# A change to a kernel

A Trainium2 kernel in raw Bass. Each change is traced through the code before it is run; then its result is given, and at the end why.

## The inputs

From the reference program:

~~~python
kernel_name = 'mk_vit_tower_d1_tok_img1024_r4_e6463e'
~~~

The reference program's inputs, by name, type and shape:

~~~text
x: float32 [16, 256, 256, 1]
L0_tok_Wa: float32 [1024, 1]
L0_tok_ba: float32 [1]
L0_tok_Wd1: float32 [3072, 3]
L0_tok_bd1: float32 [3]
L0_tok_Wd2: float32 [12288, 3]
L0_tok_bd2: float32 [3]
L0_tok_Wd3: float32 [49152, 3]
L0_tok_bd3: float32 [3]
L0_attn_Wq: float32 [256, 256]
L0_attn_Wk: float32 [256, 256]
L0_attn_Wv: float32 [256, 256]
L0_attn_Wo: float32 [256, 256]
L0_ffn_wf: float32 [256, 256]
L0_ffn_uf: float32 [256, 256]
L0_ffn_bf: float32 [256]
L0_ffn_wi: float32 [256, 256]
L0_ffn_ui: float32 [256, 256]
L0_ffn_bi: float32 [256]
L0_ffn_wc: float32 [256, 256]
L0_ffn_uc: float32 [256, 256]
L0_ffn_bc: float32 [256]
L0_ffn_wo: float32 [256, 256]
L0_ffn_uo: float32 [256, 256]
L0_ffn_bo: float32 [256]
L0_ffn_in_c: float32 [256]
~~~

## The kernel

This version passes the check below. Parts that the changes do not touch are left out, as marked.

~~~python
from contextlib import ExitStack
import numpy as np
# ... lines 3 to 8 stand in the diff
AX_X = mybir.AxisListType.X
P = 128
IMAGES = 16
S = 256
D = 256
HEADS = 16
DH = D // HEADS
TILES = S // P
KT = D // P
IMG = TILES * D
# ... lines 19 to 23 left out
QK_ROWS = len(Q_BLOCKS) * DH
# ... lines 25 to 28 left out
XW = BR * BC
# ... lines 30 to 33 left out
GROUPS = 4
LOGITS = 3 * GROUPS
# ... lines 36 to 42 stand in the diff
PV_GROUPS = 4
JOBS = ["XT1", "MT", "Q", "K", "WO", "V", "SUM", "XT2", "F", "I", "G", "X"]
JOB_BANK = {"XT1": 0, "MT": 1, "Q": 0, "K": 1, "WO": 0, "V": 1, "SUM": 0, "XT2": 1, "F": 0, "I": 1, "G": 0, "X": 1}
# ... lines 46 to 48 left out
HALF_AT = {"F": 0, "X": 1}
# ... lines 50 to 59 left out
    bank = JOB_BANK[job]
# ... lines 61 to 69 left out
        self.par = t % 2
        looped = k is not None
        self.front = looped or t < IMAGES
        self.middle = looped or 1 <= t <= IMAGES
        self.back = looped or t >= 2
        self.pair = looped or t // 2 + 1 < PAIRS
        self.next_front = looped or t + 1 < IMAGES
    def has(self, job):
        if job == "SUM":
            return self.pair and self.par == 0
        if job == "MT":
            return self.middle
        return self.front if job in FRONT else self.back
    def at(self, count):
        if self.k is None:
            return count(self.t)
        return self.k * (count(self.t + 2) - count(self.t)) + count(self.t)
def wait(eng, sem, slot, count):
    if slot.k is None and count(slot.t) <= 0:
        return
    assert count(slot.t) > 0
    eng.wait_ge(sem, slot.at(count))
def all_slots(eng, body):
    for t in range(FIRST_LOOPED):
        body(Slot(t))
    with eng.Fori(0, LOOPS) as k:
        for s in range(2):
# ... lines 97 to 103 stand in the diff
            return ctx.enter_context(nc.sbuf_tensor(name, shape, dt))
        def ps(name, shape):
# ... lines 106 to 114 stand in the diff
        k_parts = sb("k_parts", [P, 3, 2, S], BF16)
# ... lines 116 to 128 stand in the diff
        neg_max = sb("neg_max", [P, TILES, HEADS])
        neg_max_parts = sb("neg_max_parts", [P, TILES, MAX_PARTS, HEADS], BF16)
        max_rows = sb("max_rows", [MAX_PARTS * HEADS, S], BF16)
# ... lines 132 to 159 left out
        neg_half = sb("neg_half", [P, TILES])
        eps = sb("eps", [P, TILES])
        spare = sb("spare", [P, 1])
        stage = ps("stage", [P, 2, 512])
        s1 = ps("s1", [P, 2, 512])
        s2 = ps("s2", [P, 2, 512])
        pv = ps("pv", [P, 2, 2, S])
        consts_set = sem("consts_set")
        pool_set = sem("pool_set")
        pads_set = sem("pads_set")
        dve_set = sem("dve_set")
        tok_in = sem("tok_in")
        tokw_in = sem("tokw_in")
# ... lines 173 to 178 stand in the diff
        dots_done = sem("dots_done")
        tok_small = sem("tok_small")
# ... lines 181 to 184 left out
        stage_emptied = [sem("stage_emptied0"), sem("stage_emptied1")]
# ... lines 186 to 193 left out
        pv_done, inv_ready, attn_ready = sem("pv_done"), sem("inv_ready"), sem("attn_ready")
# ... lines 195 to 203 left out
        pre_ready, tanh_ready = sem("pre_ready"), sem("tanh_ready")
        out_even, out_odd = sem("out_even"), sem("out_odd")
        stored = sem("stored")
        block = ctx.enter_context(nc.Block())
        def full(eng, slot, job):
            wait(eng, stage_full[JOB_BANK[job]], slot, lambda t: jobs_before(t, job) + 1)
        def emptied(eng, slot, job):
# ... lines 211 to 219 stand in the diff
            src, n = tok_x, XW
            for lv in range(1, LEVELS + 1):
# ... lines 222 to 226 left out
                eng.tensor_tensor(tok_t[:, 0:h], even[:, 0], even[:, 1], ALU.add).then_inc(tok_step, 1)
# ... lines 228 to 230 left out
                dst = tok_c[lv]
# ... lines 232 to 301 left out
        def tok_softmax(eng, slot):
# ... lines 303 to 311 left out
            eng.tensor_tensor(band_w[:, :], tok_exp[:, :], band_s[:, :], ALU.mult).then_inc(tok_small, 1)
        def tok_sum_matmul(eng):
            eng.matmul(bank("SUM")[:, 0:LOGITS], same_image[:, :], dots[:, :], start=True, stop=True)\
               .then_inc(stage_full[JOB_BANK["SUM"]], 1)
        LN = [(bn1, mv1, ln1, xn1), (bn2, mv2, ln2, xn2)]
# ... lines 317 to 323 stand in the diff
            last.then_inc(bn_done[which], 1)
            wait(eng, bn_done[which], slot, LN_COUNT[which])
            eng.memset(spare[:, :], 0.0)
            for i in range(TILES):
                last = eng.bn_aggr(mv[:, i, :], bn[:, i, :])
            last.then_inc(mv_done[which], 1)
        def ln_rstd(eng, slot, which):
            _, mv, ln, _ = LN[which]
            wait(eng, mv_done[which], slot, LN_COUNT[which])
            eng.tensor_tensor(ln[:, 0, :], mv[:, :, 1], eps[:, :], ALU.add).then_inc(eps_done[which], 1)
            wait(eng, eps_done[which], slot, LN_COUNT[which])
            eng.tensor_tensor(ln[:, 1, :], ln[:, 0, :], neg_half[:, :], ALU.pow).then_inc(rstd_done[which], 1)
        def ln_shift(eng, slot, which):
            _, mv, ln, _ = LN[which]
            wait(eng, rstd_done[which], slot, LN_COUNT[which])
            eng.scalar_tensor_tensor(out=ln[:, 2, :], in0=mv[:, :, 0], scalar=-1.0, in1=ln[:, 1, :],
# ... lines 340 to 346 stand in the diff
                                      bias=ln[:, 2, i:i + 1])
            last.then_inc(xn_ready[which], 1)
        BEFORE_FIRST = Slot(-1)
        def store_pair(sp, p_value):
            sp.dma_start(scratch[bass.ds(p_value, 1)].rearrange("o p x -> (o p) x"), tok_x[:, :]).then_inc(rec_out, 16)
        def load_hidden(sp, p_value, first_image):
            pair = scratch[bass.ds(p_value, 1)].rearrange("o (i b ch) (r c) -> (o i) b r ch c", i=2, ch=2, c=BC)
# ... lines 354 to 360 stand in the diff
        HIDDEN_DMAS = 2 * TILES * 2 * 16
        @block.sync
        def _(sp):
            sp.dma_start(tok_x[:, :], x[0]).then_inc(tok_in, 16)
            sp.dma_start(tok_weights[:, :], tok_w).then_inc(tokw_in, 16)
# ... lines 366 to 378 stand in the diff
                    pixels = x[p_value] if slot.k is None else x[bass.ds(p_value, 1)].rearrange("o p x -> (o p) x")
                    sp.dma_start(tok_x[:, :], pixels).then_inc(tok_in, 16)
                if slot.middle:
# ... lines 382 to 384 left out
                if slot.front:
                    for ready, sem_, parts, stack, blocks in ((q3_ready, q_stacked, q_parts, q_stack, Q_BLOCKS),
                                                              (k3_ready, k_stacked, k_parts, k_stack, K_BLOCKS)):
                        wait(sp, ready, slot, lambda t: t + 1)
# ... lines 389 to 407 stand in the diff
            pool.memset(ident[:, :], 0.0).then_inc(pool_set, 1)
# ... lines 409 to 412 left out
            for m in (ident, ident_b):
                pool.affine_select(out=m[:, :], in_=m[:, :], compare_op=ALU.not_equal, fill=1.0, base=0,
                                   pattern=[[-1, P]], channel_multiplier=1).then_inc(consts_set, 1)
            pool.affine_select(out=mask_qk[:, :], in_=mask_qk[:, :], compare_op=ALU.is_ge, fill=MASKED, base=0,
                               pattern=[[-1, P]], channel_multiplier=1).then_inc(consts_set, 1)
# ... lines 418 to 429 stand in the diff
                    wait(pool, tok_in, slot, lambda t: 16 * (t // 2 + 2))
                    tok_forward(pool, slot)
                if slot.pair and slot.par == 1:
                    small_wait(pool, slot, SMALL)
                    tok_backward(pool, slot)
                if slot.back:
                    ln_rstd(pool, slot, 1)
# ... lines 437 to 449 stand in the diff
                for job in JOBS:
# ... lines 451 to 458 stand in the diff
                            act.copy(q_parts[:, 0], bank(job).rearrange("p (m t) -> p m t", m=2)).then_inc(q1_ready, 1)
                        elif job == "K":
                            full(act, slot, job)
                            wait(act, k_stacked, slot, lambda t: 96 * t)
                            act.copy(k_parts[:, 0], bank(job).rearrange("p (m t) -> p m t", m=2)).then_inc(k1_ready, 1)
                            emptied(act, slot, "Q")
# ... lines 465 to 471 stand in the diff
                                last = act.copy(v_pad[:, slot.par, i, :, 0:4:3, :], src[:, i])
                            last.then_inc(stage_emptied[JOB_BANK[job]], 1)
# ... lines 474 to 481 stand in the diff
                            wait(act, c_ready, slot, lambda t: t - 1)
                            for m in range(KT):
                                last = act.activation(gate[:, g, m, :], bank(job)[:, m * S:(m + 1) * S], ACT.Tanh,
                                                      scale=0.5 if job in "FI" else 1.0, bias=gate_b[:, g, m:m + 1])
# ... lines 486 to 492 stand in the diff
                            rows = bank(job)[0:MAX_PARTS * HEADS, :].bitcast(BF16)[:, 0:S]
                            act.copy(max_rows[:, :], rows).then_inc(stage_emptied[JOB_BANK[job]], 1)
                    if job == "WO" and slot.front:
                        emptied(act, slot, "K")
# ... lines 497 to 502 stand in the diff
                        if n % 3 == 0:
                            wait(act, pv_done, slot, lambda t: PV_GROUPS * (t - 1) + n // 3 - 1)
                        wait(act, s2_full, slot, lambda t: S2_BANKS * (t - 1) + n + 1)
                        act.activation(probs[:, n % PROB_RING, :], s2[:, n % 2, :], ACT.Exp, scale=SCALE)\
# ... lines 507 to 527 stand in the diff
            for g, lv in enumerate((3, 3, 2, 1)):
                dve.memset(logit_s[:, 3 * g:3 * g + 3], 0.5 ** lv)
                dve.memset(band_s[:, 3 * g:3 * g + 3], 0.25 ** lv)
            dve.memset(c2[:, :, :], 0.0).then_inc(c_half, 1)
            dve.wait_ge(tok_in, 16)
            tok_forward(dve, FIRST_PAIR)
# ... lines 534 to 540 stand in the diff
            dve.tensor_scalar(gate_b[:, 0:2, :], half_col[:, 0:2, :], 0.5, None, ALU.mult)
            dve.tensor_copy(gate_b[:, 2, :], half_col[:, 2, :]).then_inc(c_ready, 1)
            tok_softmax(dve, FIRST_PAIR)
# ... lines 544 to 550 stand in the diff
            def slot_dve(slot):
                if slot.middle:
# ... lines 553 to 555 left out
                    dve.tensor_tensor(neg_max_parts[:, :, 1, :], neg_max[:, :, :], neg_max_parts[:, :, 0, :],
                                      ALU.subtract).then_inc(max_parts_ready, 1)
                for job in JOBS:
# ... lines 559 to 565 stand in the diff
                        elif job == "Q":
                            wait(dve, q1_ready, slot, lambda t: t + 1)
                            dve.tensor_tensor(q_rest[:, :], bank(job), q_parts[:, 0].rearrange("p m t -> p (m t)"),
                                              ALU.subtract).then_inc(stage_emptied[JOB_BANK[job]], 1)
# ... lines 570 to 579 left out
                        elif job == "G":
# ... lines 581 to 584 left out
                            emptied(dve, slot, "G")
                            dve.scalar_tensor_tensor(out=i, in0=i, scalar=1.0, in1=g, op0=ALU.add, op1=ALU.mult)\
                               .then_inc(c_half, 1)
# ... lines 588 to 593 stand in the diff
                                          k_parts[:, 1].rearrange("p m t -> p (m t)"), ALU.subtract)\
                           .then_inc(k3_ready, 1)
                    if job == "V" and slot.has("SUM"):
# ... lines 597 to 604 left out
                    for n in S1_AT.get(job, ()) if slot.front else ():
                        wait(dve, s1_full, slot, lambda t: S1_BANKS * t + n + 1)
                        if n < 4:
                            src, dst = s1[:, n % 2, :].rearrange("p (h k) -> p h k", h=4), neg_max[:, 0, 4 * n:4 * n + 4]
                        else:
                            src = s1[:, n % 2, :].rearrange("p (h k) -> p h k", h=2)
                            dst = neg_max[:, 1, 2 * (n - 4):2 * (n - 4) + 2]
# ... lines 612 to 621 stand in the diff
            all_slots(dve, slot_dve)
            dve.wait_ge(stage_full[1], jobs_before(SLOTS - 1, "X") + 2)
            dve.tensor_tensor(cu[:, :, :], stage[:, 1, :].rearrange("p (i c) -> p i c", i=TILES),
                              bo_row[:, :].unsqueeze(1).to_broadcast([P, TILES, D]), ALU.add).then_inc(cu_ready, 1)
            dve.wait_ge(cu_ready, 1)
            dve.wait_ge(stage_emptied[1], jobs_before(SLOTS - 1, "X") + 1)
# ... lines 628 to 646 stand in the diff
            pe.wait_ge(dots_done, DOTS)
            tok_sum_matmul(pe)
            def begin(slot, job):
                wait(pe, stage_emptied[JOB_BANK[job]], slot, lambda t: jobs_before(t, job))
            def transposes(job, xn):
                out4 = bank(job).rearrange("p (k t) -> p k t", k=KT)
                for i in range(TILES):
                    for k in range(KT):
# ... lines 655 to 676 stand in the diff
                    wait(pe, attn_ready, slot, lambda t: 2 * (t - 1))
# ... lines 678 to 684 stand in the diff
                    transposes(job, xn1)
                elif job in "QK":
                    begin(slot, job)
# ... lines 688 to 698 stand in the diff
                    tok_sum_matmul(pe)
                elif job == "XT2":
# ... lines 701 to 703 left out
                elif job in "FIG":
                    begin(slot, job)
                    if job == "F":
# ... lines 707 to 716 stand in the diff
                    rows = bank(job)[0:MAX_PARTS * HEADS, :].bitcast(BF16)
                    for i in range(TILES):
                        last = pe.transpose(rows[:, i * P:(i + 1) * P],
                                            neg_max_parts[:, i].rearrange("p a h -> p (a h)"), ident_b[:, :])
                    last.then_inc(stage_full[JOB_BANK[job]], 1)
            def max_scores(slot, n):
# ... lines 723 to 726 left out
                dst = s1[:, n % 2, :]
# ... lines 728 to 732 left out
                for m, h in enumerate(heads):
                    last = pe.matmul(by_head[:, m, :], q_stack[0:QK_ROWS, slot.par, h, i * P:(i + 1) * P],
                                     k_stack[0:QK_ROWS, slot.par, h, 0:keys], start=False, stop=True,
                                     skip_group_check=True)
# ... lines 737 to 739 left out
            def group_heads(g):
                return [8 * (g // 2) + 2 * j + g % 2 for j in range(4)]
            def exp_scores(slot, n):
                g, part = divmod(n, 3)
                par = 1 - slot.par
# ... lines 745 to 751 stand in the diff
                by_head = s2[:, n % 2, :].rearrange("p (h q) -> p h q", q=queries)
                pe.matmul(by_head[:, :, 0:P], ident_b[:, :], mask_kq[:, :].unsqueeze(1).to_broadcast([P, len(heads), P]),
                          start=True, stop=False, skip_group_check=True)
                for m, h in enumerate(heads):
                    last = pe.matmul(by_head[:, m, :], k_stack[0:S2_ROWS, par, place(h), i * P:(i + 1) * P],
                                     q_stack[0:S2_ROWS, par, place(h), S - queries:S], start=False, stop=True,
                                     skip_group_check=True)
                last.then_inc(s2_full, 1)
            def times_v(slot, g):
                half, which = divmod(g, 2)
                par = 1 - slot.par
# ... lines 763 to 781 stand in the diff
                    if slot.has(job):
# ... lines 783 to 787 left out
                    if slot.middle and job in PV_AT:
                        times_v(slot, PV_AT[job])
# ... lines 790 to 804 stand in the diff
    for lv, name in ((1, "Wd3"), (2, "Wd2"), (3, "Wd1")):
        rows, cols = (S >> lv) // 32, (D >> lv) // 2
# ... lines 807 to 809 left out
    tok_w = np.concatenate(parts, axis=1)
    tok_w = np.concatenate([tok_w, tok_w], axis=0)
# ... lines 812 to 819 stand in the diff
    from concourse.bass_utils import run_bass_kernel_spmd
    nc = bacc.Bacc("TRN2", target_bir_lowering=False, num_devices=1)
    arrays = _lay_out(inputs)
# ... lines 823 to 828 stand in the diff
~~~

## The check

Each version is built for the chip and then run in the instruction-level simulator with its race detector on. The run must end, and the outputs must be finite and agree with the reference within bounds. A version can fail by a data race, a semaphore race, a deadlock, NaN or inf, wrong values, a read of memory that it has not written, or a refusal by the build. The simulator fills memory that was never written with NaN and refuses most reads of bytes that still belong to an earlier tile.

## Change 1, to the kernel above

~~~diff
--- before.py
+++ after.py
@@ -3,6 +3,7 @@
 import concourse.bass as bass
 from concourse import mybir
 F32 = mybir.dt.float32
+F32R = mybir.dt.float32r
 BF16 = mybir.dt.bfloat16
 ALU = mybir.AluOpType
 ACT = mybir.ActivationFunctionType
@@ -36,7 +37,9 @@
 W_OFF = {1: 0, 2: 9 * BAND[0], 3: 9 * (BAND[0] + BAND[1])}
 W_A = 9 * sum(BAND)
 W_ALL = W_A + BAND[2]
-WQ, WK, WV, WO, WF, WI, WC, WX, UF, UI, UC, UX = range(12)
+SPLIT = WQ, WK, WV, WF, WI, WC, WX = range(7)
+WHOLE = WO, UF, UI, UC, UX = range(5)
+RING = 8
 S1_BANKS = 12
 S2_BANKS = 12
 PROB_RING = 6
@@ -97,7 +100,7 @@
             body(Slot(FIRST_LOOPED + s, k))
     for t in range(FIRST_LOOPED + 2 * LOOPS, SLOTS):
         body(Slot(t))
-def build(nc, x, weights, tok_w, tok_b, col_b, bo, out, scratch):
+def build(nc, x, weights, tok_w, tok_b, col_b, bo, halves, out, scratch, spill):
     ctx = ExitStack()
     with ctx:
         def sb(name, shape, dt=F32):
@@ -106,9 +109,12 @@
             return ctx.enter_context(nc.psum_tensor(name, shape, F32))
         def sem(name):
             return ctx.enter_context(nc.semaphore(name))
-        hidden = sb("hidden", [P, IMAGES * IMG])
+        hidden = sb("hidden", [P, RING * IMG])
         xo = sb("xo", [P, IMAGES * IMG])
-        w_all = sb("w_all", [P, 12, KT, D])
+        w_hi = sb("w_hi", [P, len(SPLIT), KT, D], F32R)
+        w_lo = sb("w_lo", [P, len(SPLIT), KT, D], F32R)
+        w_all = sb("w_all", [P, len(WHOLE), KT, D])
+        w_raw = xo[:, RING * IMG:(RING + len(SPLIT)) * IMG].rearrange("p (w k c) -> p w k c", w=len(SPLIT), k=KT)
         q_stack = sb("q_stack", [P, 2, HEADS, S], BF16)
         k_stack = sb("k_stack", [P, 2, HEADS, S], BF16)
         q_parts = sb("q_parts", [P, 3, 2, S], BF16)
@@ -116,13 +122,18 @@
         q_rest = sb("q_rest", [P, 2 * S])
         k_rest = sb("k_rest", [P, 2 * S])
         v_pad = sb("v_pad", [P, 2, TILES, HEADS // 2, 4, DH])
-        ones_pad = sb("ones_pad", [P, 2, 2 * DH])
         xn1 = sb("xn1", [P, TILES, D])
         xn2 = sb("xn2", [P, TILES, D])
-        xt1 = sb("xt1", [P, KT, S])
-        xt2 = sb("xt2", [P, KT, S])
+        xt1 = [sb("xt1_hi", [P, KT, S], F32R), sb("xt1_lo", [P, KT, S], F32R)]
+        xt2 = [sb("xt2_hi", [P, KT, S], F32R), sb("xt2_lo", [P, KT, S], F32R)]
         probs = sb("probs", [P, PROB_RING, 512])
-        row_inv = sb("row_inv", [P, 2, S])
+        first_v = sb("first_v", [P, S])
+        second_sum = sb("second_sum", [P, S])
+        pair_v = sb("pair_v", [P, S])
+        row_sum = sb("row_sum", [P, S])
+        row_inv = sb("row_inv", [P, S])
+        side = sb("side", [P, 2])
+        low16, high16 = side[:, 0:1], side[:, 1:2]
         attn_t = sb("attn_t", [P, 2, S])
         gate = sb("gate", [P, 3, 2, S])
         c2 = sb("c2", [P, KT, S])
@@ -173,6 +184,12 @@
         small_in = sem("small_in")
         qkv_in = sem("qkv_in")
         rest_in = sem("rest_in")
+        ffn_in = sem("ffn_in")
+        w_hi_ready, w_lo_ready = sem("w_hi_ready"), sem("w_lo_ready")
+        xt_hi_ready = [sem("xt1_hi_ready"), sem("xt2_hi_ready")]
+        parts_ready, pair_ready, sum_ready, turned_ready = (sem(n) for n in ("parts_ready", "pair_ready", "sum_ready",
+                                                                             "turned_ready"))
+        spilled, reloaded = sem("spilled"), [sem("reloaded_even"), sem("reloaded_odd")]
         x_in = tok_in
         u_scaled = sem("u_scaled")
         tok_step = sem("tok_step")
@@ -211,9 +228,8 @@
             wait(eng, stage_emptied[JOB_BANK[job]], slot, lambda t: jobs_before(t, job) + 1)
         def bank(job):
             return stage[:, JOB_BANK[job], :]
-        def image(buf, slot, back):
-            return buf[:, bass.ds(slot.at(lambda t: (t - back) * IMG), IMG)] if slot.k is not None else \
-                buf[:, (slot.t - back) * IMG:(slot.t - back + 1) * IMG]
+        def residual(slot, back):
+            return hidden[:, bass.ds(slot.at(lambda t: t - back) % RING * IMG, IMG)]
         def tok_wait(eng, slot, n):
             wait(eng, tok_step, slot, lambda t: TOK_STEPS * (t // 2 + 1) + n)
         def tok_forward(eng, slot):
@@ -317,7 +333,7 @@
         LN_COUNT = [lambda t: t + 2, lambda t: t - 1]
         def ln_stats(eng, slot, which):
             bn, mv, _, _ = LN[which]
-            src = image(hidden, slot, -1 if which == 0 else 2).rearrange("p (i c) -> p i c", i=TILES)
+            src = residual(slot, -1 if which == 0 else 2).rearrange("p (i c) -> p i c", i=TILES)
             eng.memset(spare[:, :], 0.0)
             for i in range(TILES):
                 last = eng.bn_stats(bn[:, i, :], src[:, i, :])
@@ -340,7 +356,7 @@
                                      op0=ALU.mult, op1=ALU.mult).then_inc(shift_done[which], 1)
         def ln_apply(eng, slot, which):
             _, _, ln, xn = LN[which]
-            src = image(hidden, slot, -1 if which == 0 else 2).rearrange("p (i c) -> p i c", i=TILES)
+            src = residual(slot, -1 if which == 0 else 2).rearrange("p (i c) -> p i c", i=TILES)
             wait(eng, shift_done[which], slot, LN_COUNT[which])
             for i in range(TILES):
                 last = eng.activation(xn[:, i, :], src[:, i, :], ACT.Identity, scale=ln[:, 1, i:i + 1],
@@ -354,7 +370,7 @@
             for i in range(2):
                 for tile in range(TILES):
                     blocks = P // BR
-                    off = (first_image + i) * IMG + tile * D
+                    off = (first_image % RING + i) * IMG + tile * D
                     for ch in range(2):
                         sp.dma_start(hidden[:, bass.ds(off + ch * BC, BC)],
                                      pair[i, tile * blocks:(tile + 1) * blocks, :, ch, :]).then_inc(hidden_in, 16)
@@ -366,13 +382,15 @@
             sp.dma_start(logit_b[:, 0:1], tok_b[0:1].partition_broadcast(P)).then_inc(small_in, 16)
             sp.dma_start(logit_b[:, 3:LOGITS], tok_b[1:10].partition_broadcast(P)).then_inc(small_in, 16)
             sp.dma_start(half_col[:, :, :], col_b).then_inc(small_in, 16)
+            sp.dma_start(side[:, :], halves).then_inc(small_in, 16)
             sp.dma_start(bo_row[:, :], bo.partition_broadcast(P)).then_inc(small_in, 16)
-            sp.dma_start(w_all[:, WQ:WO, :, :], weights[:, WQ:WO]).then_inc(qkv_in, 16)
+            sp.dma_start(w_raw[:, WQ:WF], weights[:, WQ:WF]).then_inc(qkv_in, 16)
+            sp.dma_start(w_raw[:, WF:], weights[:, WF:len(SPLIT)]).then_inc(ffn_in, 16)
             sp.wait_ge(tok_step, TOK_STEPS)
             store_pair(sp, 0)
             sp.wait_ge(rec_out, 16)
             load_hidden(sp, 0, 0)
-            sp.dma_start(w_all[:, WO:12, :, :], weights[:, WO:12]).then_inc(rest_in, 16)
+            sp.dma_start(w_all[:, :, :, :], weights[:, len(SPLIT):]).then_inc(rest_in, 16)
             def slot_dmas(slot):
                 if slot.pair and slot.par == 0:
                     p_value = slot.at(lambda t: t // 2 + 1)
@@ -389,19 +407,38 @@
                         for b, part in enumerate(blocks):
                             sp.dma_start(stack[DH * b:DH * (b + 1), slot.par].rearrange("r h t -> r (h t)"),
                                          parts[:, part].rearrange("p m t -> p (m t)")).then_inc(sem_, 16)
+                if slot.back and (slot.k is not None or slot.t - 2 < RING):
+                    emptied(sp, slot, "WO")
+                    sp.dma_start(spill[bass.ds(slot.at(lambda t: t - 2), 1)].rearrange("o p x -> (o p) x"),
+                                 residual(slot, 2)).then_inc(spilled, 16)
                 if slot.pair and slot.par == 1:
+                    if slot.k is not None:
+                        wait(sp, spilled, slot, lambda t: 16 * (t - 1))
                     tok_wait(sp, slot, TOK_STEPS)
                     p_value = slot.at(lambda t: t // 2 + 1)
                     store_pair(sp, p_value)
                     wait(sp, rec_out, slot, lambda t: 16 * (t // 2 + 2))
                     load_hidden(sp, p_value, slot.at(lambda t: t + 1))
             all_slots(sp, slot_dmas)
-            with sp.Fori(0, IMAGES // 2) as k:
+            def store_image(k, s, ready):
+                sp.wait_ge(ready, k + 1)
+                sp.dma_start(out[bass.ds((2 * k + s + RING) % IMAGES, 1)].rearrange("o (i p) c -> p (o i) c", p=P),
+                             xo[:, bass.ds((2 * k + s + RING) % IMAGES * IMG, IMG)].rearrange("p (i c) -> p i c", i=TILES))\
+                  .then_inc(stored, 16)
+            def reload(k, s):
+                sp.dma_start(hidden[:, bass.ds((2 * k + s) * IMG, IMG)],
+                             spill[bass.ds(2 * k + s, 1)].rearrange("o p x -> (o p) x")).then_inc(reloaded[s], 16)
+            for s, ready in ((0, out_even), (1, out_odd)):
+                store_image(0, s, ready)
+                reload(0, s)
+            with sp.Fori(1, RING // 2) as k:
                 for s, ready in ((0, out_even), (1, out_odd)):
-                    sp.wait_ge(ready, k + 1)
-                    sp.dma_start(out[bass.ds(2 * k + s, 1)].rearrange("o (i p) c -> p (o i) c", p=P),
-                                 xo[:, bass.ds((2 * k + s) * IMG, IMG)].rearrange("p (i c) -> p i c", i=TILES))\
-                      .then_inc(stored, 16)
+                    store_image(k, s, ready)
+                    sp.wait_ge(reloaded[s], 16 * k)
+                    reload(k, s)
+            with sp.Fori(RING // 2, IMAGES // 2) as k:
+                for s, ready in ((0, out_even), (1, out_odd)):
+                    store_image(k, s, ready)
             sp.wait_ge(stored, 16 * IMAGES)
         @block.gpsimd
         def _(pool):
@@ -418,12 +455,17 @@
             pool.affine_select(out=mask_kq[:, :], in_=mask_kq[:, :], compare_op=ALU.is_ge, fill=MASKED, base=0,
                                pattern=[[1, P]], channel_multiplier=-1).then_inc(consts_set, 1)
             for par in range(2):
-                pool.memset(v_pad[:, par], 0.0).then_inc(pads_set, 1)
+                pool.memset(v_pad[:, par], 1.0).then_inc(pads_set, 1)
             pool.wait_ge(consts_set, 7)
-            pool.wait_ge(pads_set, 4)
+            pool.wait_ge(pads_set, 2)
             for par in range(2):
                 pool.memset(k_stack[QK_ROWS:S2_ROWS, par, :, :], 1.0).then_inc(pads_set, 1)
-            pool.wait_ge(pads_set, 6)
+            pool.wait_ge(pads_set, 4)
+            for first, end, arrived in ((WQ, WF, qkv_in), (WF, len(SPLIT), ffn_in)):
+                pool.wait_ge(arrived, 16)
+                for w in range(first, end):
+                    pool.wait_ge(w_hi_ready, w + 1)
+                    pool.tensor_tensor(w_lo[:, w], w_raw[:, w], w_hi[:, w], ALU.subtract).then_inc(w_lo_ready, 1)
             ln_rstd(pool, BEFORE_FIRST, 0)
             def slot_pool(slot):
                 if slot.pair and slot.par == 0:
@@ -437,13 +479,23 @@
                 if slot.next_front:
                     ln_rstd(pool, slot, 0)
             all_slots(pool, slot_pool)
-            with pool.Fori(0, IMAGES // 2) as k:
-                at = 2 * k * IMG
+            def finish_even(k):
+                xo_at = bass.ds((2 * k + RING) % IMAGES * IMG, IMG)
+                pool.tensor_tensor(xo[:, xo_at], xo[:, xo_at], hidden[:, bass.ds(2 * k % RING * IMG, IMG)], ALU.add)\
+                    .then_inc(out_even, 1)
+            with pool.Fori(0, RING // 2) as k:
                 pool.wait_ge(tanh_ready, 2 * k + 1)
-                pool.tensor_tensor(xo[:, bass.ds(at, IMG)], xo[:, bass.ds(at, IMG)], hidden[:, bass.ds(at, IMG)],
-                                   ALU.add).then_inc(out_even, 1)
+                finish_even(k)
+            with pool.Fori(RING // 2, IMAGES // 2) as k:
+                pool.wait_ge(reloaded[0], 16 * k + 16 - 8 * RING)
+                pool.wait_ge(tanh_ready, 2 * k + 1)
+                finish_even(k)
         @block.scalar
         def _(act):
+            for first, end, arrived in ((WQ, WF, qkv_in), (WF, len(SPLIT), ffn_in)):
+                act.wait_ge(arrived, 16)
+                for w in range(first, end):
+                    act.copy(w_hi[:, w], w_raw[:, w]).then_inc(w_hi_ready, 1)
             tok_exps(act, FIRST_PAIR)
             ln_apply(act, BEFORE_FIRST, 0)
             def slot_act(slot):
@@ -451,8 +503,8 @@
                     if slot.has(job):
                         if job == "XT1":
                             full(act, slot, job)
-                            act.copy(xt1[:, :, :], bank(job).rearrange("p (k t) -> p k t", k=KT))\
-                               .then_inc(stage_emptied[JOB_BANK[job]], 1)
+                            act.copy(xt1[0][:, :, :], bank(job).rearrange("p (k t) -> p k t", k=KT))\
+                               .then_inc(xt_hi_ready[0], 1)
                         elif job == "Q":
                             full(act, slot, job)
                             wait(act, q_stacked, slot, lambda t: 96 * t)
@@ -465,7 +517,7 @@
                             act.copy(q_parts[:, 1], q_rest[:, :].rearrange("p (m t) -> p m t", m=2)).then_inc(q2_ready, 1)
                         elif job == "V":
                             if slot.k is None and slot.t == 0:
-                                act.wait_ge(pads_set, 6)
+                                act.wait_ge(pads_set, 4)
                             full(act, slot, job)
                             src = bank(job).rearrange("p (i g s r) -> p i g s r", i=TILES, s=2, r=DH)
                             for i in range(TILES):
@@ -474,8 +526,8 @@
                         elif job == "XT2":
                             ln_apply(act, slot, 1)
                             full(act, slot, job)
-                            act.copy(xt2[:, :, :], bank(job).rearrange("p (k t) -> p k t", k=KT))\
-                               .then_inc(stage_emptied[JOB_BANK[job]], 1)
+                            act.copy(xt2[0][:, :, :], bank(job).rearrange("p (k t) -> p k t", k=KT))\
+                               .then_inc(xt_hi_ready[1], 1)
                         elif job in "FIG":
                             g = "FIG".index(job)
                             full(act, slot, job)
@@ -486,7 +538,7 @@
                             last.then_inc(stage_emptied[JOB_BANK[job]], 1)
                         elif job == "X":
                             full(act, slot, job)
-                            act.copy(image(xo, slot, 2), bank(job)).then_inc(stage_emptied[JOB_BANK[job]], 1)
+                            act.copy(xo[:, bass.ds(slot.at(lambda t: (t - 2) * IMG), IMG)], bank(job)).then_inc(stage_emptied[JOB_BANK[job]], 1)
                         elif job == "MT":
                             full(act, slot, job)
                             wait(act, max_stacked, slot, lambda t: 16 * (t - 1))
@@ -497,6 +549,13 @@
                         act.copy(k_parts[:, 1], k_rest[:, :].rearrange("p (m t) -> p m t", m=2)).then_inc(k2_ready, 1)
                     if job == "XT2" and slot.has("SUM"):
                         tok_exps(act, slot)
+                    if slot.middle and job in HALF_AT:
+                        half = HALF_AT[job]
+                        wait(act, pv_done, slot, lambda t: PV_GROUPS * (t - 1) + 2 * half + 2)
+                        wait(act, attn_ready, slot, lambda t: 2 * (t - 1) + half)
+                        act.activation(first_v[:, :], pv[:, half, 0], ACT.Copy, scale=low16)
+                        act.activation(second_sum[:, :], pv[:, half, 1], ACT.Copy, scale=low16)\
+                           .then_inc(parts_ready, 1)
                     if job == "G" and slot.next_front:
                         ln_apply(act, slot, 0)
                     for n in S2_AT.get(job, ()) if slot.middle else ():
@@ -507,21 +566,18 @@
                            .then_inc(probs_ready, 1)
             all_slots(act, slot_act)
             with act.Fori(0, IMAGES) as k:
+                at = bass.ds((k + RING) % IMAGES * IMG, IMG)
                 act.wait_ge(pre_ready, k + 1)
-                act.activation(xo[:, bass.ds(k * IMG, IMG)], xo[:, bass.ds(k * IMG, IMG)], ACT.Tanh)\
-                   .then_inc(tanh_ready, 1)
+                act.activation(xo[:, at], xo[:, at], ACT.Tanh).then_inc(tanh_ready, 1)
         @block.vector
         def _(dve):
             dve.memset(same_image[:, :], 0.0)
             dve.memset(eps[:, :], EPS)
-            dve.memset(neg_half[:, :], -0.5)
-            dve.memset(ones_pad[:, :, :], 0.0).then_inc(dve_set, 1)
+            dve.memset(spare[:, :], 0.0).then_inc(dve_set, 1)
             dve.wait_ge(dve_set, 1)
-            dve.memset(ones_pad[:, 0, 0:DH], 1.0)
-            dve.memset(ones_pad[:, 1, DH:2 * DH], 1.0).then_inc(pads_set, 2)
             for i in range(2):
                 dve.memset(same_image[64 * i:64 * (i + 1), 64 * i:64 * (i + 1)], 1.0).then_inc(consts_set, 1)
-            dve.memset(spare[:, :], 0.0).then_inc(consts_set, 1)
+            dve.memset(neg_half[:, :], -0.5).then_inc(consts_set, 1)
             dve.memset(dots[:, 0:3], 0.0)
             dve.memset(logit_b[:, 1:2], 0.0)
             dve.memset(logit_b[:, 2:3], MASKED)
@@ -534,7 +590,7 @@
             dve.wait_ge(tokw_in, 16)
             dve.wait_ge(c_half, 1)
             tok_dots(dve, FIRST_PAIR)
-            dve.wait_ge(small_in, 64)
+            dve.wait_ge(small_in, 80)
             tok_logits(dve, FIRST_PAIR)
             for m in range(KT):
                 dve.tensor_scalar(c2[:, m, :], c2[:, m, :], half_col[:, 3, m:m + 1], 2.0, ALU.add, ALU.mult)
@@ -544,7 +600,7 @@
             small_wait(dve, FIRST_PAIR, SMALL)
             tok_backward(dve, FIRST_PAIR)
             dve.wait_ge(rest_in, 16)
-            dve.tensor_scalar(w_all[:, UF:12, :, :], w_all[:, UF:12, :, :], 0.5, None, ALU.mult).then_inc(u_scaled, 1)
+            dve.tensor_scalar(w_all[:, UF:, :, :], w_all[:, UF:, :, :], 0.5, None, ALU.mult).then_inc(u_scaled, 1)
             dve.wait_ge(hidden_in, HIDDEN_DMAS)
             ln_stats(dve, BEFORE_FIRST, 0)
             ln_shift(dve, BEFORE_FIRST, 0)
@@ -559,7 +615,7 @@
                     if slot.has(job):
                         if job == "WO":
                             full(dve, slot, job)
-                            h = image(hidden, slot, 2)
+                            h = residual(slot, 2)
                             dve.tensor_tensor(h, h, bank(job), ALU.add).then_inc(stage_emptied[JOB_BANK[job]], 1)
                             emptied(dve, slot, job)
                             ln_stats(dve, slot, 1)
@@ -588,6 +644,12 @@
                             wait(dve, c_half, slot, lambda t: t)
                             dve.scalar_tensor_tensor(out=c, in0=f, scalar=0.5, in1=i, op0=ALU.mult, op1=ALU.add)\
                                .then_inc(c_ready, 1)
+                    if job in ("XT1", "XT2") and slot.has(job):
+                        n = int(job[2]) - 1
+                        xt = (xt1, xt2)[n]
+                        wait(dve, xt_hi_ready[n], slot, lambda t: t + 1 - 2 * n)
+                        dve.tensor_tensor(xt[1][:, :, :], bank(job).rearrange("p (k t) -> p k t", k=KT), xt[0][:, :, :],
+                                          ALU.subtract).then_inc(stage_emptied[JOB_BANK[job]], 1)
                     if job == "WO" and slot.front:
                         wait(dve, k2_ready, slot, lambda t: t + 1)
                         dve.tensor_tensor(k_parts[:, 2].rearrange("p m t -> p (m t)"), k_rest[:, :],
@@ -612,10 +674,20 @@
                         dve.tensor_reduce(dst, src, AX_X, ALU.max, negate=True).then_inc(s1_emptied, 1)
                     if slot.middle and job in HALF_AT:
                         half = HALF_AT[job]
-                        wait(dve, pv_done, slot, lambda t: PV_GROUPS * (t - 1) + 2 * half + 2)
-                        dve.reciprocal(row_inv[:, half], pv[:, half, 1]).then_inc(inv_ready, 1)
-                        wait(dve, inv_ready, slot, lambda t: 2 * (t - 1) + half + 1)
-                        dve.tensor_tensor(attn_t[:, half], pv[:, half, 0], row_inv[:, half], ALU.mult)\
+                        here = lambda t: 2 * (t - 1) + half + 1
+                        wait(dve, parts_ready, slot, here)
+                        dve.scalar_tensor_tensor(out=row_sum[:, :], in0=pv[:, half, 0], scalar=high16,
+                                                 in1=second_sum[:, :], op0=ALU.mult, op1=ALU.add).then_inc(sum_ready, 1)
+                        dve.scalar_tensor_tensor(out=pair_v[:, :], in0=pv[:, half, 1], scalar=high16,
+                                                 in1=first_v[:, :], op0=ALU.mult, op1=ALU.add).then_inc(pair_ready, 1)
+                        wait(dve, sum_ready, slot, here)
+                        dve.memset(spare[:, :], 0.0)
+                        dve.stream_shuffle(row_inv[:, :], row_sum[:, :], [*range(DH, 2 * DH), *range(DH)])\
+                           .then_inc(turned_ready, 1)
+                        wait(dve, turned_ready, slot, here)
+                        dve.reciprocal(row_inv[:, :], row_inv[:, :]).then_inc(inv_ready, 1)
+                        wait(dve, inv_ready, slot, here)
+                        dve.tensor_tensor(attn_t[:, half], pair_v[:, :], row_inv[:, :], ALU.mult)\
                            .then_inc(attn_ready, 1)
                     if job == "G" and slot.next_front:
                         ln_shift(dve, slot, 0)
@@ -628,19 +700,26 @@
             flat_cu = cu[:, :, :].rearrange("p i c -> p (i c)")
             def pre(at):
                 dve.tensor_tensor(xo[:, at], xo[:, at], flat_cu, ALU.add).then_inc(pre_ready, 1)
-            pre(slice(0, IMG))
-            pre(slice(IMG, 2 * IMG))
+            def place_of(j):
+                return bass.ds((j + RING) % IMAGES * IMG, IMG)
             def finish_odd(k):
-                at = bass.ds((2 * k + 1) * IMG, IMG)
+                at = place_of(2 * k + 1)
                 dve.wait_ge(tanh_ready, 2 * k + 2)
-                dve.tensor_tensor(xo[:, at], xo[:, at], hidden[:, at], ALU.add).then_inc(out_odd, 1)
-            with dve.Fori(0, IMAGES // 2 - 1) as k:
-                pre(bass.ds((2 * k + 2) * IMG, IMG))
-                pre(bass.ds((2 * k + 3) * IMG, IMG))
+                dve.tensor_tensor(xo[:, at], xo[:, at], hidden[:, bass.ds((2 * k + 1) % RING * IMG, IMG)], ALU.add)\
+                   .then_inc(out_odd, 1)
+            pre(place_of(0))
+            pre(place_of(1))
+            with dve.Fori(0, RING // 2) as k:
+                pre(place_of(2 * k + 2))
+                pre(place_of(2 * k + 3))
                 finish_odd(k)
-            last = slice((IMAGES - 1) * IMG, IMAGES * IMG)
-            dve.wait_ge(tanh_ready, IMAGES)
-            dve.tensor_tensor(xo[:, last], xo[:, last], hidden[:, last], ALU.add).then_inc(out_odd, 1)
+            with dve.Fori(RING // 2, IMAGES // 2 - 1) as k:
+                pre(place_of(2 * k + 2))
+                pre(place_of(2 * k + 3))
+                dve.wait_ge(reloaded[1], 16 * k + 16 - 8 * RING)
+                finish_odd(k)
+            dve.wait_ge(reloaded[1], 8 * RING)
+            finish_odd(IMAGES // 2 - 1)
         @block.tensor
         def _(pe):
             pe.wait_ge(consts_set, 7)
@@ -655,22 +734,28 @@
                         last = pe.transpose(out4[:, k, i * P:(i + 1) * P], xn[:, i, k * P:(k + 1) * P], ident[:, :])
                 last.then_inc(stage_full[JOB_BANK[job]], 1)
             def product(dst, terms):
-                n = len(terms) * KT
-                for a, (lhs, rhs) in enumerate(terms):
-                    for k in range(KT):
-                        last = pe.matmul(dst, lhs(k), rhs(k), start=(a == 0 and k == 0), stop=(a * KT + k == n - 1))
+                for n, (lhs, rhs) in enumerate(terms):
+                    last = pe.matmul(dst, lhs, rhs, start=(n == 0), stop=(n == len(terms) - 1))
                 return last
-            def by_feature(job, *pairs):
+            def split_terms(a, b, cols_a, cols_b):
+                return [(a[i][:, k, cols_a], b[j][:, k, cols_b]) for k in range(KT) for i, j in ((0, 0), (1, 0), (0, 1))]
+            def split_weight(w):
+                return w_hi[:, w], w_lo[:, w]
+            EVERY = slice(0, S)
+            def by_feature(job, w, xt, u=None):
                 for m in range(2):
                     cols = slice(m * P, (m + 1) * P)
-                    last = product(bank(job)[:, m * S:(m + 1) * S],
-                                   [(lambda k, w=w, c=cols: w_all[:, w, k, c], lambda k, b=b: b[:, k, :]) for w, b in pairs])
+                    terms = split_terms(split_weight(w), xt, cols, EVERY)
+                    if u is not None:
+                        terms += [(w_all[:, u, k, cols], c2[:, k, :]) for k in range(KT)]
+                    last = product(bank(job)[:, m * S:(m + 1) * S], terms)
                 last.then_inc(stage_full[JOB_BANK[job]], 1)
-            def by_token(b, w, xt):
+            def by_token(b, terms):
                 for i in range(TILES):
-                    last = product(stage[:, b, i * D:(i + 1) * D],
-                                   [(lambda k, i=i: xt[:, k, i * P:(i + 1) * P], lambda k: w_all[:, w, k, :])])
+                    last = product(stage[:, b, i * D:(i + 1) * D], terms(slice(i * P, (i + 1) * P)))
                 last.then_inc(stage_full[b], 1)
+            def whole_terms(xt, w):
+                return lambda toks: [(xt[:, k, toks], w_all[:, w, k, :]) for k in range(KT)]
             def job_matmuls(slot, job):
                 if job == "WO":
                     begin(slot, job)
@@ -678,7 +763,7 @@
                     if slot.k is not None and slot.par == 0:
                         pe.wait_ge(rest_in, 16)
                         pe.wait_ge(u_scaled, 1)
-                    by_token(JOB_BANK[job], WO, attn_t)
+                    by_token(JOB_BANK[job], whole_terms(attn_t, WO))
                 elif job == "XT1":
                     begin(slot, job)
                     wait(pe, xn_ready[0], slot, lambda t: t + 1)
@@ -688,11 +773,11 @@
                     if job == "Q":
                         emptied(pe, slot, "XT1")
                     if slot.k is None and slot.t == 0:
-                        pe.wait_ge(qkv_in, 16)
-                    by_feature(job, (WQ if job == "Q" else WK, xt1))
+                        pe.wait_ge(w_lo_ready, len(SPLIT))
+                    by_feature(job, WQ if job == "Q" else WK, xt1)
                 elif job == "V":
                     begin(slot, job)
-                    by_token(JOB_BANK[job], WV, xt1)
+                    by_token(JOB_BANK[job], lambda toks: split_terms(xt1, split_weight(WV), toks, EVERY))
                 elif job == "SUM":
                     begin(slot, job)
                     wait(pe, dots_done, slot, lambda t: DOTS * (t // 2 + 2))
@@ -707,10 +792,10 @@
                         emptied(pe, slot, "XT2")
                         wait(pe, c_ready, slot, lambda t: t - 1)
                     g = "FIG".index(job)
-                    by_feature(job, (WF + g, xt2), (UF + g, c2))
+                    by_feature(job, WF + g, xt2, UF + g)
                 elif job == "X":
                     begin(slot, job)
-                    by_token(JOB_BANK[job], WX, xt2)
+                    by_token(JOB_BANK[job], lambda toks: split_terms(xt2, split_weight(WX), toks, EVERY))
                 elif job == "MT":
                     begin(slot, job)
                     wait(pe, max_parts_ready, slot, lambda t: t)
@@ -745,7 +830,7 @@
                 if n == 0:
                     wait(pe, max_stacked, slot, lambda t: 16 * t)
                     if slot.k is None:
-                        pe.wait_ge(pads_set, 6)
+                        pe.wait_ge(pads_set, 4)
                 wait(pe, probs_ready, slot, lambda t: S2_BANKS * (t - 1) + n - 1)
                 heads = group_heads(g)[2 * part:2 * part + 2] if part < 2 else group_heads(g)
                 i, queries = (0, S) if part < 2 else (1, P)
@@ -763,19 +848,15 @@
                 wait(pe, probs_ready, slot, lambda t: S2_BANKS * (t - 1) + 3 * (g + 1))
                 if which == 0:
                     wait(pe, attn_ready, slot, lambda t: 2 * (t - 1) - 1 + half)
-                for values in (True, False):
-                    for i, queries in ((0, S), (1, P)):
-                        for j, h in enumerate(group_heads(g)):
-                            b = (3 * g + (j // 2 if i == 0 else 2)) % PROB_RING
-                            m = j % 2 if i == 0 else j
-                            if values:
-                                lhs = v_pad[:, par, i, h // 2, 2 * which:2 * which + 2, :].rearrange("p a r -> p (a r)")
-                            else:
-                                lhs = ones_pad[:, which, :]
-                            last = pe.matmul(pv[32 * j:32 * (j + 1), half, 0 if values else 1, S - queries:S], lhs,
-                                             probs[:, b, m * queries:(m + 1) * queries],
-                                             start=(values and which == 0 and i == 0), stop=(which == 1 and i == 1),
-                                             skip_group_check=True)
+                for i, queries in ((0, S), (1, P)):
+                    for j, h in enumerate(group_heads(g)):
+                        b = (3 * g + (j // 2 if i == 0 else 2)) % PROB_RING
+                        m = j % 2 if i == 0 else j
+                        lhs = v_pad[:, par, i, h // 2, 2 * which:2 * which + 2, :].rearrange("p a r -> p (a r)")
+                        last = pe.matmul(pv[32 * j:32 * (j + 1), half, which, S - queries:S], lhs,
+                                         probs[:, b, m * queries:(m + 1) * queries],
+                                         start=(which == 0 and i == 0), stop=(which == 1 and i == 1),
+                                         skip_group_check=True)
                 last.then_inc(pv_done, 1)
             def slot_pe(slot):
                 for job in JOBS:
@@ -790,15 +871,16 @@
             all_slots(pe, slot_pe)
             pe.wait_ge(stage_emptied[1], jobs_before(SLOTS - 1, "X") + 1)
             pe.wait_ge(c_ready, IMAGES + 1)
-            by_token(1, UX, c2)
+            by_token(1, whole_terms(c2, UX))
 def _lay_out(inputs):
     a = {k: np.asarray(v) for k, v in inputs.items()}
     def tiles(w):
         return w.reshape(KT, P, D).transpose(1, 0, 2)
     def by_row_of_head(w):
         return w.reshape(D, 2, HEADS // 2, DH).transpose(0, 1, 3, 2).reshape(D, D)
-    mats = [by_row_of_head(a["L0_attn_Wq"].T), by_row_of_head(a["L0_attn_Wk"].T), a["L0_attn_Wv"].T, a["L0_attn_Wo"].T]
-    mats += [a["L0_ffn_" + n].T for n in ("wf", "wi", "wc", "wo", "uf", "ui", "uc", "uo")]
+    mats = [by_row_of_head(a["L0_attn_Wq"].T), by_row_of_head(a["L0_attn_Wk"].T), a["L0_attn_Wv"].T]
+    mats += [a["L0_ffn_" + n].T for n in ("wf", "wi", "wc", "wo")] + [a["L0_attn_Wo"].T]
+    mats += [a["L0_ffn_" + n].T for n in ("uf", "ui", "uc", "uo")]
     weights = np.stack([tiles(m) for m in mats], axis=1)
     vhd = [1, 0, 2]
     parts = []
@@ -812,8 +894,10 @@
     tok_b = np.concatenate([a["L0_tok_ba"]] + [a["L0_tok_" + n][vhd] for n in ("bd1", "bd2", "bd3")])
     x = a["x"].reshape(PAIRS, 2, S // BR, BR, 2, BC).transpose(0, 1, 2, 4, 3, 5).reshape(PAIRS, P, XW)
     col_b = np.stack([a["L0_ffn_" + n].reshape(KT, P).T for n in ("bf", "bi", "bc", "in_c")], axis=1)
+    high = (np.arange(P) // DH % 2).astype(np.float32)
+    halves = np.stack([1 - high, high], axis=1)
     arrays = {"x_in": x, "weights_in": weights, "tok_w_in": tok_w, "tok_b_in": tok_b, "col_b_in": col_b,
-              "bo_in": a["L0_ffn_bo"]}
+              "bo_in": a["L0_ffn_bo"], "halves_in": halves}
     return {k: np.ascontiguousarray(v) for k, v in arrays.items()}
 def kernel(**inputs):
     import concourse.bacc as bacc
@@ -823,6 +907,7 @@
     args = [nc.dram_tensor(k, v.shape, mybir.dt.from_np(v.dtype), kind="ExternalInput").ap() for k, v in arrays.items()]
     out = nc.dram_tensor("out", (IMAGES, S, D), F32, kind="ExternalOutput").ap()
     scratch = nc.dram_tensor("scratch", (PAIRS, P, XW), F32, kind="Internal").ap()
-    build(nc, *args, out, scratch)
+    spill = nc.dram_tensor("spill", (IMAGES, P, IMG), F32, kind="Internal").ap()
+    build(nc, *args, out, scratch, spill)
     result = run_bass_kernel_spmd(nc, [arrays], core_ids=[0])
     return result.results[0]["out"]
~~~

### Trace

1. The diff, in order.
- Constants: weights split into SPLIT (7) and WHOLE (5); `RING = 8`.
- Buffers: `hidden` halves to 8 images; `w_hi`, `w_lo`, hi/lo `xt1`/`xt2` in F32R; `w_raw` is a view of `xo` images 8 to 14; `ones_pad` goes; `first_v`, `second_sum`, `pair_v`, `row_sum`, `side` come.
- Semaphores for these, and for spill and reload.
- `residual` indexes `hidden` modulo 8, also in the layer norms and `load_hidden`.
- SP: `halves` load, two weight loads into `w_raw`, spill per looped back slot, tail stores with reloads.
- Pool: `v_pad` filled with 1.0, `pads_set` counts 2 and 4, `w_lo`, tail in two loops.
- ACT: `w_hi`, hi copies, two scaled reads of `pv`, rotated tanh.
- DVE: startup memsets, lo subtracts, new normalisation, rotated tail.
- PE: three-term products; `times_v` with one matmul per head and tile.
- Host: weight order, `halves`, `spill` in DRAM.

2. Space. `hidden` gives back 16384 bytes and `ones_pad` 256. Weights grow from 24576 to 28672+10240, or +14336; `xt` +4096; the normalisation buffers +3072; `side` 8. Net is +4872 bytes. The total cannot be formed, because many allocations are left out.

3. Startup counts. `consts_set` must reach 7: DVE previously gave two `same_image` increments and one from `spare`; now the third comes from `neg_half`. Unchanged. `pads_set` loses the two from `ones_pad`, and the pool waits fall from 4 and 6 to 2 and 4; ACT and PE wait 4. `small_in` has five DMAs, 80. `dve_set` still gets its one.

4. Weights. Is `w_raw` overwritten before the split reads it? ACT copies after `qkv_in`/`ffn_in`, Pool subtracts after `w_hi_ready` reaches w+1, and PE waits `w_lo_ready` 7 before Q of slot 0. Image 8 of `xo` is first written by X at slot 10, downstream of PE. Host order is q, k, v, wf, wi, wc, wo, then Wo, uf, ui, uc, uo, which matches both ranges. `w_all[:, UF:]` scales the same four matrices.

5. Split activations. At XT1 ACT increments `xt_hi_ready[0]` and only DVE's subtract increments `stage_emptied`, so there is one increment per job as before. DVE waits t+1 for XT1 and t-1 for XT2: 1 at slot 0, and 1 at slot 2, the first back slot. The bank is read by ACT, then DVE, never together. Q waits `emptied(XT1)` and F waits `emptied(XT2)`, so PE sees both halves. Could DVE block ahead of work that ACT needs? XT1 needs `xn_ready[0]`, made in the previous slot at G. XT2 needs DVE's second `ln_shift`; that call is in lines left out, so its position is not decided here.

6. Attention values. `v_pad[..., 0:4:3, :]` fills columns 0 and 3, and 1 and 2 stay 1.0. For `which` 0 the lhs is V then ones; for 1, ones then V. Thus `pv[half,0]` has values low and sums high in each 32 partitions, and `pv[half,1]` the reverse. `pair_v` is pv0·low + pv1·high; `row_sum` is pv0·high + pv1·low. The shuffle swaps 16-partition halves, so each divisor meets its own head.

7. PSUM bits. `pv[:, half]` is 2·256·4 = 2048 bytes, one bank. Does the `which` 1 group, which has no start, add to stale data? The start of `which` 0 clears the written bits of the whole bank in the quadrant; the Trainium skill's PSUM page states that the next matmul without the flag then overwrites. Each `j` has its own quadrant. All 32 rows and 256 columns are written, so no NaN is multiplied by zero.

8. Ordering of that block. ACT waits `pv_done` 4(t-1)+2half+2 and `attn_ready` 2(t-1)+half, so the single `first_v`/`second_sum` are free: slot 1 half 0 needs none, half 1 needs 1. DVE reads the bank only after `parts_ready`, with no ACT overlap. PE rewrites a bank after `attn_ready`, which follows both engines' reads. `pair_ready` is never waited on: is `pair_v` read too early? The reciprocal is issued three instructions later and its completion is waited on through `inv_ready`. The Trainium skill's VectorE queue is strict FIFO, and its VectorE page says one intervening op removes the stale read. Each `scalar_tensor_tensor` has one PSUM tensor input, which is allowed. Whether ACT reaches the F wait with six exps already issued depends on the unprinted `S2_AT` and `PV_AT`.

9. Ring reuse. At odd slot t SP loads images t+1 and t+2 over t-7 and t-6. At t=7 that is images 8, 9 over 0, 1, whose last slots were 2 and 3. Spills run one per back slot from t=2, so t-1 by slot t; the looped wait `16 * (t - 1)` demands all of them: 96 at t=7, 192 at t=13. Each spill follows `emptied(WO)`, after the residual add. SP waits that semaphore every back slot, which also puts ACT and DVE readers of slot t-5 behind it. The wait sits after Q and K stacking; k3 is produced after DVE's WO work, so no cycle appears. `first_image` is even, so `% RING + i` never crosses 8.

10. Tail. Order is images 8..15, then 0..7, with `hidden` at j%8. `reload(0,0)` writes place 0 after `out_even` reaches 1, hence after image 8 was read. Reloads are chained by `16 * k`. Consumers wait 16k+16-64: 16 at k=4, 64 at k=7; DVE's final wait is 64. `pre` runs 2+8+6=16 times, `finish_odd` 4+3+1=8, stores 2+6+8=16, matching `16 * IMAGES`. Spills of images 0 to 7 were awaited at slot 13.

11. Operands. Split matmuls have F32R on both sides; `u` and WO terms stay F32 on both. F32R data is written under that name by ACT, DVE or Pool, never by plain DMA. Pool touches only SBUF.

12. No fault follows from the printed lines. The riskiest new access is the load into the ring over an image still to be spilled, closed by `wait(sp, spilled, slot, lambda t: 16 * (t - 1))`. What stays open is the SBUF total, the position of DVE's second `ln_shift` and the unprinted schedule tables. The forecast is that the version passes.

Verdict before the run: it passes the check (chance of passing: 75 in 100).

### Result

The version passed the check.

## Why change 1 passed

A near version failed with a semaphore race:

~~~text
SemaphoreRace: SP (I-4357) waits for semaphore $118 spilled >= 16, which can be met by SP (I-168) (incremented it to 16) and also by SP (I-206) (incremented it to 32): on hardware the wait may pass after either.
~~~

From that version to this one (the hunks that bear on the fault; one other is left out):

~~~diff
--- before.py
+++ after.py
@@ -190,5 +190,5 @@
         parts_ready, pair_ready, sum_ready, turned_ready = (sem(n) for n in ("parts_ready", "pair_ready", "sum_ready",
                                                                              "turned_ready"))
-        spilled, reloaded = sem("spilled"), sem("reloaded")
+        spilled, reloaded = sem("spilled"), [sem("reloaded_even"), sem("reloaded_odd")]
         x_in = tok_in
         u_scaled = sem("u_scaled")
@@ -414,5 +414,5 @@
                 if slot.pair and slot.par == 1:
                     if slot.k is not None:
-                        wait(sp, spilled, slot, lambda t: 16 * (t - 2))
+                        wait(sp, spilled, slot, lambda t: 16 * (t - 1))
                     tok_wait(sp, slot, TOK_STEPS)
                     p_value = slot.at(lambda t: t // 2 + 1)
@@ -426,9 +426,15 @@
                              xo[:, bass.ds((2 * k + s + RING) % IMAGES * IMG, IMG)].rearrange("p (i c) -> p i c", i=TILES))\
                   .then_inc(stored, 16)
-            with sp.Fori(0, RING // 2) as k:
+            def reload(k, s):
+                sp.dma_start(hidden[:, bass.ds((2 * k + s) * IMG, IMG)],
+                             spill[bass.ds(2 * k + s, 1)].rearrange("o p x -> (o p) x")).then_inc(reloaded[s], 16)
+            for s, ready in ((0, out_even), (1, out_odd)):
+                store_image(0, s, ready)
+                reload(0, s)
+            with sp.Fori(1, RING // 2) as k:
                 for s, ready in ((0, out_even), (1, out_odd)):
                     store_image(k, s, ready)
-                    sp.dma_start(hidden[:, bass.ds((2 * k + s) * IMG, IMG)],
-                                 spill[bass.ds(2 * k + s, 1)].rearrange("o p x -> (o p) x")).then_inc(reloaded, 16)
+                    sp.wait_ge(reloaded[s], 16 * k)
+                    reload(k, s)
             with sp.Fori(RING // 2, IMAGES // 2) as k:
                 for s, ready in ((0, out_even), (1, out_odd)):
@@ -482,5 +488,5 @@
                 finish_even(k)
             with pool.Fori(RING // 2, IMAGES // 2) as k:
-                pool.wait_ge(reloaded, 32 * k + 16 - 16 * RING)
+                pool.wait_ge(reloaded[0], 16 * k + 16 - 8 * RING)
                 pool.wait_ge(tanh_ready, 2 * k + 1)
                 finish_even(k)
@@ -710,7 +717,7 @@
                 pre(place_of(2 * k + 2))
                 pre(place_of(2 * k + 3))
-                dve.wait_ge(reloaded, 32 * k + 32 - 16 * RING)
+                dve.wait_ge(reloaded[1], 16 * k + 16 - 8 * RING)
                 finish_odd(k)
-            dve.wait_ge(reloaded, 16 * RING)
+            dve.wait_ge(reloaded[1], 8 * RING)
             finish_odd(IMAGES // 2 - 1)
         @block.tensor
~~~

The place most easily broken is the count on `spilled`. At an odd slot t, `load_hidden` overwrites images t-7 and t-6, so their spills must have landed. Spills start at slot 2 and are issued just before the wait, so t-1 have been issued by then.

`wait(sp, spilled, slot, lambda t: 16 * (t - 1))` asks for all of them: 32 at slot 3, 96 at slot 7. No subset can meet it.

The near version asked for `16 * (t - 2)`, one DMA short. Its message, a wait for 16 met by I-168 (to 16) and I-206 (to 32), fits slot 3 with two spills in flight (likely slot). The checker's rule, for these DMAs: an increment that a wait does not count must be ordered after the wait or after the increments that it counts. The Trainium skill's DMA page gives the chip's reason: a DMA's engines increment separately, so a later DMA can fill the count before an earlier one has landed.

The reloads are kept safe the same way. The near version put them all on one `reloaded`; here there is one semaphore per parity, and `sp.wait_ge(reloaded[s], 16 * k)` lets only one reload per semaphore be in flight. The message does not show that the reload part alone would have failed (not run).

The trace in hindsight. The forecast was right. Step 9 decided it: t-1 spills and a wait for "all of them: 96 at t=7, 192 at t=13" recount correctly, and step 10 names the `16 * k` chain. Neither states why a count short of all issued DMAs can race.

Step 9 is false in "Spills run one per back slot from t=2" and in "SP waits that semaphore every back slot". The block runs only under `slot.k is not None or slot.t - 2 < RING`, so slots peeled after the loop skip it. No ring load depends on those.

Steps 2, 5 and 8 left open the SBUF total, the place of DVE's second `ln_shift`, and `S2_AT` with `PV_AT`, all in unprinted lines. The pass settles these for the build and the simulator.

To carry over. When several DMAs in flight share one semaphore, check that each increment a wait does not count, later ones included, is ordered after the wait or after the increments it counts, as when the waiting engine issues all of them itself and asks for the full count issued so far, or when each DMA is waited for before the next is issued on that semaphore.
